# Block sizing from the mean edge count, preparation scratch placed inside the gather buffer, and a finer split of the initial load of x

A Trainium2 kernel in raw Bass, reviewed for correctness before it was run.

## The reference

~~~python
import numpy as np
import jax
import jax.numpy as jnp
def _softmax(x, axis=-1):
    return jax.nn.softmax(x, axis=axis)
def _gelu(x):
    return jax.nn.gelu(x, approximate=True)
def _silu(x):
    return jax.nn.silu(x)
def _sigmoid(x):
    return jax.nn.sigmoid(x)
def _layernorm(x, axis=-1, eps=1e-05):
    m = jnp.mean(x, axis=axis, keepdims=True)
    v = jnp.var(x, axis=axis, keepdims=True)
    return (x - m) / jnp.sqrt(v + eps)
def _scatter_add(tgt, idx, src, axis=0):
    return tgt.at[idx].add(src)
def _segment_sum(src, seg, n):
    return jax.ops.segment_sum(src, seg, n)
kernel_name = 'mk_gnn_preln_d2_gnn_r16_5e939a'
def setup_inputs(seed: int=0):
    np.random.seed(seed)
    _w = jnp.asarray
    def _rec_inputs():
        import jax
        import jax.numpy as jnp
        _gk = jax.random.key(seed)
        x = -0.0003713 + 1 * jax.random.normal(jax.random.fold_in(_gk, 1), (6250, 256), jnp.float32)
        _s = jax.random.randint(jax.random.fold_in(_gk, 2), (50000,), 0, 6250, jnp.int32)
        _d = jax.random.randint(jax.random.fold_in(_gk, 3), (50000,), 0, 6250, jnp.int32)
        _loop = jnp.arange(6250, dtype=jnp.int32)
        src = jnp.concatenate([_s, _d, _loop])
        dst = jnp.concatenate([_d, _s, _loop])
        _o = jnp.argsort(dst, stable=True)
        src = src[_o]
        dst = dst[_o]
        edge_type_8 = jax.random.randint(jax.random.fold_in(_gk, 13), (106250,), 0, 8, jnp.int32)
        return (x, src, dst, edge_type_8)
    x, src, dst, edge_type_8 = _rec_inputs()
    def _L0_gnn_setup():
        import jax, jax.numpy as jnp
        import numpy as np
        N, E, D, R, L = (3125, 15625, 256, 8, 3)
        key = jax.random.key(seed)
        k = jax.random.split(key, 7)
        scale = 1.0 / np.sqrt(D)
        x = jax.random.normal(k[0], (N, D), dtype=jnp.float32)
        edge_index = jax.random.randint(k[1], (2, E), 0, N, dtype=jnp.int64)
        edge_type = jax.random.randint(k[2], (E,), 0, R, dtype=jnp.int64)
        W_rel = jax.random.normal(k[3], (L, R, D, D), dtype=jnp.float32) * scale
        W_root = jax.random.normal(k[4], (L, D, D), dtype=jnp.float32) * scale
        bias = jax.random.normal(k[5], (L, D), dtype=jnp.float32) * 0.02
        return {'x': x, 'edge_index': edge_index, 'edge_type': edge_type, 'W_rel': W_rel, 'W_root': W_root, 'bias': bias}
    _L0_gnn_all = _L0_gnn_setup()
    _L0_gnn_in = {k: v for k, v in _L0_gnn_all.items() if k in ('W_rel', 'W_root', 'bias')}
    del _L0_gnn_all
    def _L1_gnn_setup():
        import jax, jax.numpy as jnp
        import numpy as np
        N_NODES = 6250
        N_EDGES = 200000
        IN_F = 256
        OUT_F = 256
        NEG_SLOPE = 0.2
        key = jax.random.key(seed)
        ks = jax.random.split(key, 8)
        x = jax.random.normal(ks[0], (N_NODES, IN_F), dtype=jnp.float32)
        Wv = jax.random.normal(ks[1], (IN_F, OUT_F), dtype=jnp.float32) / np.sqrt(IN_F)
        bv = jnp.zeros((OUT_F,), dtype=jnp.float32)
        wq = jax.random.normal(ks[2], (OUT_F,), dtype=jnp.float32) / np.sqrt(OUT_F)
        bq = jnp.zeros((), dtype=jnp.float32)
        wk = jax.random.normal(ks[3], (OUT_F,), dtype=jnp.float32) / np.sqrt(OUT_F)
        bk = jnp.zeros((), dtype=jnp.float32)
        src = jax.random.randint(ks[4], (N_EDGES,), 0, N_NODES, dtype=jnp.int32)
        dst = jax.random.randint(ks[5], (N_EDGES,), 0, N_NODES, dtype=jnp.int32)
        return {'x': x, 'Wv': Wv, 'bv': bv, 'wq': wq, 'bq': bq, 'wk': wk, 'bk': bk, 'src': src, 'dst': dst}
    _L1_gnn_all = _L1_gnn_setup()
    _L1_gnn_in = {k: v for k, v in _L1_gnn_all.items() if k in ('Wv', 'bv', 'wq', 'bq', 'wk', 'bk')}
    del _L1_gnn_all
    return {'x': x, 'src': src, 'dst': dst, 'edge_type_8': edge_type_8, 'L0_gnn_W_rel': _L0_gnn_in['W_rel'], 'L0_gnn_W_root': _L0_gnn_in['W_root'], 'L0_gnn_bias': _L0_gnn_in['bias'], 'L1_gnn_Wv': _L1_gnn_in['Wv'], 'L1_gnn_bv': _L1_gnn_in['bv'], 'L1_gnn_wq': _L1_gnn_in['wq'], 'L1_gnn_bq': _L1_gnn_in['bq'], 'L1_gnn_wk': _L1_gnn_in['wk'], 'L1_gnn_bk': _L1_gnn_in['bk']}
def reference(x, src, dst, edge_type_8, L0_gnn_W_rel, L0_gnn_W_root, L0_gnn_bias, L1_gnn_Wv, L1_gnn_bv, L1_gnn_wq, L1_gnn_bq, L1_gnn_wk, L1_gnn_bk):
    import jax
    import jax.numpy as jnp
    def _L0_gnn_ref(x, edge_index, edge_type, W_rel, W_root, bias):
        import jax, jax.numpy as jnp
        import numpy as np
        N, E, D, R, L = (3125, 15625, 256, 8, 3)
        src, dst = (edge_index[0], edge_index[1])
        n_layers = W_rel.shape[0]
        for l in range(n_layers):
            xr = jnp.einsum('nd,rde->rne', x, W_rel[l])
            msg = xr[edge_type, src]
            agg = jax.ops.segment_sum(msg, dst, num_segments=x.shape[0])
            x = jax.nn.relu(agg + x @ W_root[l] + bias[l])
        return x
    def _L1_gnn_ref(x, Wv, bv, wq, bq, wk, bk, src, dst):
        import jax, jax.numpy as jnp
        import numpy as np
        N_NODES = 6250
        N_EDGES = 200000
        IN_F = 256
        OUT_F = 256
        NEG_SLOPE = 0.2
        n = x.shape[0]
        h = x @ Wv + bv
        q = h @ wq + bq
        k = h @ wk + bk
        e = q[src] + k[dst]
        c = jnp.where(e > 0, e, NEG_SLOPE * e)
        m = jax.ops.segment_max(c, dst, num_segments=n)
        ex = jnp.exp(c - m[dst])
        s = jax.ops.segment_sum(ex, dst, num_segments=n)
        attn = ex / s[dst]
        msg = h[src] * attn[:, None]
        out = jax.ops.segment_sum(msg, dst, num_segments=n)
        return out
    edge_index = jnp.stack([src, dst])
    h = jnp.maximum(_layernorm(x, axis=-1), 0.0)
    x = x + _L0_gnn_ref(h, edge_index, edge_type_8, L0_gnn_W_rel, L0_gnn_W_root, L0_gnn_bias)
    h = jnp.maximum(_layernorm(x, axis=-1), 0.0)
    x = x + _L1_gnn_ref(h, L1_gnn_Wv, L1_gnn_bv, L1_gnn_wq, L1_gnn_bq, L1_gnn_wk, L1_gnn_bk, src, dst)
    return x
_drawn_inputs = setup_inputs
def setup_inputs(seed=0):
    import zlib
    import numpy as np
    out = dict(_drawn_inputs(seed))
    spreads = {'L1_gnn_bv': (0.0, 0.8)}
    factors = {'L0_gnn_bias': 8.0, 'L1_gnn_Wv': 4.965, 'L1_gnn_wq': 8.0, 'L1_gnn_wk': 8.0}
    for name, (base, spread) in spreads.items():
        noise = np.random.default_rng([zlib.crc32(name.encode()), seed]).standard_normal(out[name].shape)
        drawn = base * np.exp(spread * noise) if base else spread * noise
        out[name] = jnp.asarray(drawn.astype(out[name].dtype))
    for name, factor in factors.items():
        out[name] = (out[name] * factor).astype(out[name].dtype)
    return out
~~~

## The kernel before

This version passed the check below.

Parts that the change does not touch are left out, as marked.

~~~python
import numpy as np
import concourse.bass as bass
from concourse import mybir
from contextlib import ExitStack
F32 = mybir.dt.float32
I32 = mybir.dt.int32
ALU = mybir.AluOpType
ACT = mybir.ActivationFunctionType
AX = mybir.AxisListType
P = 128
EPS = 1e-5
SLOPE = 0.2
FAR = 1e30
LEAST_MAX = -1e29
def gnn_program(nc, x, src, dst, etype, w_rel, w_root, bias, wv, bv, wq, bq, wk, bk, out):
    N, D = x.shape
    E = src.shape[0]
    L, R = w_rel.shape[0], w_rel.shape[1]
    K = D // P
    NT = (N + P - 1) // P
    LAST = N - (NT - 1) * P
    PAIRS = NT // 2
    assert NT % 2 == 1 and D == K * P and R % 2 == 0
    USES = [PAIRS + 1, PAIRS]
    MEAN = -(-E * P // N)
    CHUNK = 3
    CHUNKS = 2
    assert CHUNKS % 2 == 0
    SLOTS = CHUNK * CHUNKS
    BLOCK = SLOTS * P
    MAXB = -(-E // BLOCK) + 1
    EROWS = 125
    ECOLS = E // EROWS
    assert E == EROWS * ECOLS
    PADROWS = -(-MAXB * BLOCK // (EROWS * ECOLS))
    EPAD = E * (1 + PADROWS)
    G16 = 16
    GCOLS = -(-E // (P * G16))
    NGROUPS = P * GCOLS
    TROWS = NT * P * R
    HROW = D + 4
    TW = R * D
    CW = CHUNK * P
    tables = [nc.dram_tensor(f"table{l}", (TROWS, D), F32, kind="Internal").ap() for l in range(L)]
    tables_by_node = [t.rearrange("(n r) d -> n (r d)", r=R) for t in tables]
    h_table = nc.dram_tensor("h_table", (NT * P, HROW), F32, kind="Internal").ap()
    features = nc.dram_tensor("features", (NT * P, K * P), F32, kind="Internal").ap()
    code_dram = nc.dram_tensor("code_dram", (EPAD,), I32, kind="Internal").ap()
    dst_dram = nc.dram_tensor("dst_dram", (EPAD,), F32, kind="Internal").ap()
    ctx = ExitStack()
    with ctx:
        def sb(name, shape, dt=F32):
            return ctx.enter_context(nc.sbuf_tensor(name, shape, dt))
        def sem(name):
            return ctx.enter_context(nc.semaphore(name))
        def sems(name, n):
            return [sem(f"{name}{k}") for k in range(n)]
        root = sb("root", [P, NT, D])
        gathered = sb("gathered", [P, 2, SLOTS, HROW])
        masks = sb("masks", [P, 2, SLOTS, P])
        weights = sb("weights", [P, K, (R + 1) * D])
        stage = sb("stage", [P, 2, TW])
        code = sb("code", [P, NT + 1, SLOTS], I32)
        local = sb("local", [P, NT + 1, SLOTS])
        index = [sb(f"index{b}", [P, SLOTS], I32) for b in range(2)]
        x_tile = sb("x_tile", [P, 2, D])
        z = sb("z", [P, 2, D])
        xT = sb("xT", [P, 2, K, P])
        first_T = sb("first_T", [P, 2, K, P])
        first_root = sb("first_root", [P, K, D])
        bias_row = sb("bias_row", [P, D])
        wv_sb = sb("wv_sb", [P, K, D])
        bv_row = sb("bv_row", [P, D])
        wq_row = sb("wq_row", [P, D])
        wk_row = sb("wk_row", [P, D])
        bqk = sb("bqk", [P, 2])
        h_row = sb("h_row", [P, 2, HROW])
        product = sb("product", [P, D])
        summed = sb("summed", [P, D])
        key = sb("key", [P, NT + 1])
        far_max = sb("far_max", [P, NT + 1])
        far_sum = sb("far_sum", [P, NT + 1])
        all_sum = sb("all_sum", [P, NT + 1])
        stats = sb("stats", [P, 6])
        mean_var = sb("mean_var", [P, 2])
        std = sb("std", [P, 1])
        rstd = sb("rstd", [P, 1])
        eps = sb("eps", [P, 1])
        credit = sb("credit", [1, 64])
        chunk_max = sb("chunk_max", [P, CHUNKS])
        top = sb("top", [P, 1])
        neg_max = sb("neg_max", [P, 1])
        chunk_sum = sb("chunk_sum", [P, CHUNKS])
        denom = sb("denom", [P, 3])
        ident = sb("ident", [P, P])
        node_row = sb("node_row", [P, P])
        tile_base = sb("tile_base", [P, NT + 1])
        starts = sb("starts", [1, NT], I32)
        extra_blocks = sb("extra_blocks", [1, 1], I32)
        far_code = sb("far_code", [P, SLOTS], I32)
        far_dst = sb("far_dst", [P, SLOTS])
        far_local = sb("far_local", [P, SLOTS])
        scores = [weights[:, b, 0:SLOTS * P] for b in range(2)]
        attn = stage[:, :, :].rearrange("p b w -> p (b w)")[:, 0:SLOTS * P]
        prep = sb("prep", [P, 9000])
        at = [0]
        def room(rows, cols, dt=F32):
            part = prep[0:rows, at[0]:at[0] + cols]
            at[0] += cols
            return part if dt == F32 else part.bitcast(dt)
        src_i, type_i, dst_i = (room(EROWS, ECOLS, I32) for _ in range(3))
        dst_f = room(EROWS, ECOLS)
        at[0] = 0
        groups = room(P, GCOLS * G16)
        least, most = room(P, GCOLS), room(P, GCOLS)
        from_end, from_start = room(P, GCOLS), room(P, GCOLS)
        last_node = room(P, NT)
        meets = room(P, NT * GCOLS).rearrange("p (t g) -> p t g", g=GCOLS)
        other = room(P, NT * GCOLS).rearrange("p (t g) -> p t g", g=GCOLS)
        ends, over_all = room(P, 2 * NT), room(P, 2 * NT)
        start_f, length, top_length = room(1, NT), room(1, NT), room(1, 1)
        block_edges, over = room(1, 64), room(1, 64)
        assert True and at[0] <= 9000
        BOUNDS_STEPS = 10
        SOME = 9
        BESIDE = 0
        MIDDLE = 5
        CREDIT = 1
        CONSTS = 12
        sum_ps = [ctx.enter_context(nc.psum_tensor(f"sum_ps{b}", [P, 512], F32)) for b in range(2)]
        turn_ps = ctx.enter_context(nc.psum_tensor("turn_ps", [P, K, P], F32))
        NB = R // 2 + 1
        bank = [ctx.enter_context(nc.psum_tensor(f"bank{q}", [P, 512], F32)) for q in range(NB)]
        score_ps, attn_ps = bank[0:2], bank[2:4]
        consts_ready = sem("consts_ready")
        prep_step = sem("prep_step")
        prep_dma = sem("prep_dma")
        groups_loaded, numbers_ready = sem("groups_loaded"), sem("numbers_ready")
        bounds_step = sem("bounds_step")
        ends_reduced = sem("ends_reduced")
        starts_ready = sem("starts_ready")
        blocks_loaded = sem("blocks_loaded")
        blocks_local = sem("blocks_local")
        params_loaded = sem("params_loaded")
        weights_loaded = sem("weights_loaded")
        x_first, x_some, x_rest = sem("x_first"), sem("x_some"), sem("x_rest")
        x_loaded = sems("x_loaded", 2)
        stats_ready, mv_ready, rstd_ready = sem("stats_ready"), sem("mv_ready"), sem("rstd_ready")
        std_ready = sem("std_ready")
        z_ready = sems("z_ready", 2)
        turned = sems("turned", 2)
        xT_ready = sems("xT_ready", 2)
        transformed = sems("transformed", 2)
        evacuated = sems("evacuated", NB)
        stored = sems("stored", 2)
        features_stored, features_loaded = sems("features_stored", 2), sems("features_loaded", 2)
        index_ready = sems("index_ready", 2)
        arrived = [sems(f"arrived{b}_", CHUNKS) for b in range(2)]
        mask_ready = sems("mask_ready", 2)
        aggregated = [sems(f"aggregated{b}_", CHUNKS) for b in range(2)]
        summed_ready, residual_ready = sem("summed_ready"), sem("residual_ready")
        h_ready = sems("h_ready", 2)
        h_biased = sems("h_biased", 2)
        dot_ready = sem("dot_ready")
        qk_ready = sems("qk_ready", 2)
        h_stored = sems("h_stored", 2)
        code_shifted = sem("code_shifted")
        others_ready = sems("others_ready", 2)
        masked = sems("masked", 2)
        score_turned = sem("score_turned")
        scored = sems("scored", CHUNKS)
        leaked = sem("leaked")
        max_done = sem("max_done")
        top_ready = sem("top_ready")
        neg_max_ready = sem("neg_max_ready")
        exp_ready = sem("exp_ready")
        attn_turned = sems("attn_turned", CHUNKS)
        attn_ready = sems("attn_ready", CHUNKS)
        denom_step = sem("denom_step")
        out_ready = sems("out_ready", 2)
        out_stored = sems("out_stored", 2)
        far_loaded, far_index, far_arrived, far_localised = (
            sem("far_loaded"), sem("far_index"), sem("far_arrived"), sem("far_localised"))
        far_mask, far_aggregated, far_done = sem("far_mask"), sem("far_aggregated"), sem("far_done")
        f_loaded, f_index, f_arrived, f_localised = (
            sem("f_loaded"), sem("f_index"), sem("f_arrived"), sem("f_localised"))
        f_mask, f_masked, f_turned, f_scored, f_done = (
            sem("f_mask"), sem("f_masked"), sem("f_turned"), sem("f_scored"), sem("f_done"))
        f_top, f_neg, f_exp, f_inverse = sem("f_top"), sem("f_neg"), sem("f_exp"), sem("f_inverse")
        f_back, f_attn, f_aggregated = sem("f_back"), sem("f_attn"), sem("f_aggregated")
        f_sums, f_leaked = sem("f_sums"), sem("f_leaked")
        def settle(eng, *values):
            for value in values:
                if not isinstance(value, int):
# ... lines 195 to 201 left out
        def slot_columns(t, b, c):
            return t[:, b, CHUNK * c:CHUNK * (c + 1), :]
        def columns(t, c):
            return t[:, CW * c:CW * (c + 1)]
        loaded_extra = {}
        def load_extra_blocks(eng):
            eng.wait_ge(blocks_local, 1)
            loaded_extra[eng.engine] = eng.value_load(extra_blocks[0:1, 0:1], min_val=0, max_val=MAXB)
        def extra(eng):
            return loaded_extra[eng.engine]
# ... lines 212 to 226 left out
        def _(pool):
            pool.iota(node_row[:, :], [[1, P]], base=0, channel_multiplier=0,
                      allow_small_or_imprecise_dtypes=True).then_inc(consts_ready, 1)
            pool.iota(tile_base[:, :], [[P, NT + 1]], base=0, channel_multiplier=0,
                      allow_small_or_imprecise_dtypes=True).then_inc(consts_ready, 1)
            pool.memset(ident[:, :], 0.0).then_inc(prep_step, 1)
            steps = [1]
# ... lines 234 to 267 left out
            step(pool.iota(from_end, [[-1, GCOLS]], base=NGROUPS, channel_multiplier=-GCOLS,
                           allow_small_or_imprecise_dtypes=True))
            step(pool.iota(from_start, [[1, GCOLS]], base=1, channel_multiplier=GCOLS,
                           allow_small_or_imprecise_dtypes=True))
            pool.iota(block_edges, [[BLOCK, 64]], base=BLOCK, channel_multiplier=0,
                      allow_small_or_imprecise_dtypes=True).then_inc(numbers_ready, 1)
            pool.wait_ge(bounds_step, BOUNDS_STEPS)
            pool.partition_all_reduce(over_all, ends, P, bass.bass_isa.ReduceOp.max).then_inc(ends_reduced, 1)
# ... lines 276 to 283 left out
            pool.tensor_tensor(local[:, 0:NT, :], local[:, 0:NT, :],
                               tile_base[:, 0:NT].unsqueeze(2).to_broadcast([P, NT, SLOTS]), ALU.subtract
                               ).then_inc(blocks_local, 1)
            load_extra_blocks(pool)
            def gather_tile(l, j, b, table, width):
# ... lines 289 to 291 left out
                for c in range(CHUNKS):
                    settle(pool, CREDIT + use)
                    pool.wait_ge(aggregated[b][c], CREDIT + use)
                    for s in range(CHUNK * c, CHUNK * (c + 1)):
                        pool.indirect_dma_start(
                            gathered[:, b, s, 0:width], None, table,
                            bass.IndirectOffsetOnAxis(ap=index[b][:, s:s + 1], axis=0)).then_inc(arrived[b][c], 16)
            def gather_pass(l, table, width):
# ... lines 300 to 304 left out
            def far_gather(x_done, wait_index, arrives, table, width):
                settle(pool, x_done + 1)
                pool.wait_ge(wait_index, x_done + 1)
                for s in range(SLOTS):
                    pool.indirect_dma_start(
                        gathered[:, 0, s, 0:width], None, table,
                        bass.IndirectOffsetOnAxis(ap=index[0][:, s:s + 1], axis=0)).then_inc(arrives, 16)
            def conv_layer(l):
                wait_tables(l)
                nb = extra(pool)
                with pool.If(nb > 0):
                    further(pool, lambda k, i: far_gather((l * nb + k) * NT + i, far_index, far_arrived,
                                                          tables[l], D))
                    pool.wait_ge(far_done, CREDIT + (l + 1) * nb * NT)
                gather_pass(l, tables[l], D)
            for l in range(L):
                conv_layer(l)
            for b in range(2):
                pool.wait_ge(h_stored[b], 16 * CREDIT + 16 * USES[b])
            nb = extra(pool)
            with pool.If(nb > 0):
                attention_phases(pool, lambda phase, k, i, number, passed: far_gather(
                    number, f_index, f_arrived, h_table, HROW))
                pool.wait_ge(f_done, CREDIT + (2 + nb + nb + nb) * NT)
            gather_pass(L, h_table, HROW)
        @block.sync
        def _(sp):
            def load_weights(l):
                for k in range(K):
                    sp.dma_start(weights[:, k, 0:R * D].rearrange("p (r e) -> p r e", r=R),
                                 w_rel[l, :, k * P:(k + 1) * P, :].rearrange("r p e -> p r e")
                                 ).then_inc(weights_loaded, 16)
                    to = weights[:, k, R * D:(R + 1) * D] if l else first_root[:, k, :]
                    sp.dma_start(to, w_root[l, k * P:(k + 1) * P, :]).then_inc(weights_loaded, 16)
                sp.dma_start(bias_row[:, :], bias[l:l + 1, :].to_broadcast([P, D])).then_inc(weights_loaded, 16)
            def load_x(i, use, b, last=False):
                rows = LAST if last else P
                sp.wait_ge(z_ready[b], CREDIT + use)
                base = (NT - 1) * P if last else i * P
                sp.dma_start(x_tile[0:rows, b, :], x[bass.ds(base, rows), :]).then_inc(x_loaded[b], 16)
            def store_table(l, i, use, b):
                for q in range(R // 2):
                    sp.wait_ge(evacuated[q], CREDIT + NT * l + i + 1)
                sp.dma_start(tables_by_node[l][bass.ds(i * P, P), :], stage[:, b, :]
                             ).then_inc(stored[b], 16)
            def load_start(first, end, arrives):
                sp.dma_start(root[:, first:end, :], x[first * P:end * P, :].rearrange("(n p) d -> p n d", p=P)
                             ).then_inc(arrives, 16)
            load_start(0, 1, x_first)
            load_weights(0)
            load_start(1, SOME, x_some)
            load_start(SOME, NT - 1, x_rest)
            sp.wait_ge(consts_ready, CONSTS)
            sp.dma_start(root[0:LAST, NT - 1, :], x[(NT - 1) * P:N, :]).then_inc(x_rest, 16)
            for row, of in ((bv_row, bv), (wq_row, wq), (wk_row, wk)):
                sp.dma_start(row[:, :], of.unsqueeze(0).to_broadcast([P, D])).then_inc(params_loaded, 16)
            for k, of in enumerate((bq, bk)):
                sp.dma_start(bqk[:, k:k + 1], of.unsqueeze(0).to_broadcast([P, 1])).then_inc(params_loaded, 16)
            for k in range(K):
                sp.dma_start(wv_sb[:, k, :], wv[k * P:(k + 1) * P, :]).then_inc(params_loaded, 16)
            def store_features(i, j, b):
                sp.wait_ge(xT_ready[b], j + 1)
                sp.dma_start(features[bass.ds(i * P, P), :], xT[:, b, :, :].rearrange("p k n -> p (k n)")
                             ).then_inc(features_stored[b], 16)
            def load_features(i, j, b):
                sp.wait_ge(aggregated[b][CHUNKS - 1], CREDIT + j)
                sp.dma_start(first_T[:, b, :, :].rearrange("p k n -> p (k n)"), features[bass.ds(i * P, P), :]
                             ).then_inc(features_loaded[b], 16)
            def before_layers(i, j, b):
                store_features(i, j, b)
                store_table(0, i, j, b)
            over_tiles(sp, before_layers)
            for b in range(2):
                sp.wait_ge(features_stored[b], 16 * CREDIT + 16 * USES[b])
            load_extra_blocks(sp)
            nb = extra(sp)
            def far_load(number, i, k, done, loads):
                sp.wait_ge(done, CREDIT + number)
                start = sp.value_load(starts[0:1, bass.ds(i, 1)], min_val=0, max_val=E)
                at = start + (k + 1) * BLOCK
                sp.dma_start(far_code[:, :], code_dram[bass.ds(at, BLOCK)].rearrange("(p s) -> p s", p=P)
                             ).then_inc(loads, 16)
                sp.dma_start(far_dst[:, :], dst_dram[bass.ds(at, BLOCK)].rearrange("(p s) -> p s", p=P)
                             ).then_inc(loads, 16)
            def far_conv(l):
                with sp.If(nb > 0):
                    further(sp, lambda k, i: far_load((l * nb + k) * NT + i, i, k, far_done, far_loaded))
            for l in range(L - 1):
                for q in range(NB):
                    sp.wait_ge(evacuated[q], CREDIT + NT * (l + 1))
                load_weights(l + 1)
                far_conv(l)
                if l == 0:
                    load_features(0, 0, 0)
                    with sp.Fori(0, PAIRS) as j:
                        load_features(2 * j + 1, j, 1)
                        store_table(1, 2 * j, USES[0] + j, 0)
                        load_features(2 * j + 2, j + 1, 0)
                        store_table(1, 2 * j + 1, USES[1] + j, 1)
# ... lines 404 to 419 left out
            store_h(NT - 3, PAIRS - 1, 0)
            layer_norm_tile(NT - 1, PAIRS, 0, last=True)
            store_h(NT - 2, PAIRS - 1, 1)
            store_h(NT - 1, PAIRS, 0)
# ... lines 424 to 430 left out
            with sp.Fori(0, PAIRS) as j:
                store_out(2 * j, j, 0)
                store_out(2 * j + 1, j, 1)
            store_out(NT - 1, PAIRS, 0, last=True)
            for b in range(2):
                sp.wait_ge(out_stored[b], 16 * CREDIT + 16 * USES[b])
        @block.vector
        def _(dve):
# ... lines 439 to 471 left out
                normalise(root[:, i, :], j, b)
            bounds = [0]
            def step(instruction):
                bounds[0] += 1
                instruction.then_inc(bounds_step, 1)
                dve.wait_ge(bounds_step, bounds[0])
            full_g = [P, NT, GCOLS]
            def per_group(a):
                return a.unsqueeze(1).to_broadcast(full_g)
            def per_tile(a):
                return a.unsqueeze(2).to_broadcast(full_g)
            def group_ranges():
                dve.wait_ge(groups_loaded, 16)
                dve.wait_ge(numbers_ready, 1)
                grouped = groups.rearrange("p (g e) -> p g e", e=G16)
                step(nc.vector.tensor_reduce(least, grouped, AX.X, ALU.min))
                step(nc.vector.tensor_reduce(most, grouped, AX.X, ALU.max))
                step(nc.vector.tensor_scalar(last_node, tile_base[:, 0:NT], float(P - 1), None, ALU.add))
            def reach_start():
                step(nc.vector.tensor_tensor(meets, per_group(most), per_tile(tile_base[:, 0:NT]), ALU.is_ge))
                step(nc.vector.tensor_tensor(other, per_group(least), per_tile(last_node), ALU.is_le))
            def both():
                step(nc.vector.tensor_tensor(meets, meets, other, ALU.mult))
            def end_of(k, number):
                step(nc.vector.tensor_tensor(other, meets, per_group(number), ALU.mult))
                step(nc.vector.tensor_reduce(ends[:, k * NT:(k + 1) * NT], other, AX.X, ALU.max))
            def block_starts():
                assert bounds[0] == BOUNDS_STEPS
                dve.wait_ge(ends_reduced, 1)
                step(nc.vector.tensor_scalar(start_f, over_all[0:1, 0:NT], -float(G16), float(G16 * NGROUPS),
                                             ALU.mult, ALU.add))
                step(nc.vector.tensor_scalar(start_f, start_f, float(E), None, ALU.min))
                step(nc.vector.scalar_tensor_tensor(length, over_all[0:1, NT:2 * NT], float(G16), start_f,
                                                    ALU.mult, ALU.subtract))
                nc.vector.tensor_copy(starts[:, :], start_f).then_inc(starts_ready, 1)
                step(nc.vector.tensor_reduce(top_length, length, AX.X, ALU.max))
                step(nc.vector.tensor_tensor(over, block_edges, top_length.to_broadcast([1, 64]), ALU.is_lt))
                step(nc.vector.tensor_reduce(top_length, over, AX.X, ALU.add))
                nc.vector.tensor_copy(extra_blocks[:, :], top_length).then_inc(starts_ready, 1)
            def before_layers(first, end):
                with dve.Fori(first, end) as j:
                    first_norm(2 * j + 1, j, 1)
                    evacuate(2 * j, j, 0, first=True)
                    first_norm(2 * j + 2, j + 1, 0)
                    evacuate(2 * j + 1, j, 1, first=True)
            dve.wait_ge(x_first, 16)
            first_norm(0, 0, 0)
            dve.wait_ge(weights_loaded, 16 * (2 * K + 1))
            dve.wait_ge(x_some, 16)
            parts = [group_ranges, reach_start, both, lambda: end_of(0, from_end), lambda: end_of(1, from_start),
                     block_starts]
            before_layers(0, 4)
            dve.wait_ge(x_rest, 32)
            for k, part in enumerate(parts):
                part()
                before_layers(4 + 2 * k, 6 + 2 * k)
            before_layers(4 + 2 * len(parts), PAIRS)
            evacuate(NT - 1, PAIRS, 0, first=True)
            load_extra_blocks(dve)
            nb = extra(dve)
            full = [P, SLOTS, P]
            def list_rows(i, b):
                nc.vector.tensor_copy(index[b][:, :], code[:, i, :]).then_inc(index_ready[b], 1)
            def build_mask(i, b, compare):
                nc.vector.tensor_tensor(masks[:, b, :, :], node_row[:, :].unsqueeze(1).to_broadcast(full),
                                        local[:, i, :].unsqueeze(2).to_broadcast(full), compare
                                        ).then_inc(mask_ready[b], 1)
            def far_conv_block(number, i):
                dve.wait_ge(far_loaded, 32 * (number + 1))
                nc.vector.tensor_copy(index[0][:, :], far_code[:, :]).then_inc(far_index, 1)
                nc.vector.tensor_scalar(far_local[:, :], far_dst[:, :], tile_base[:, bass.ds(i, 1)], None, ALU.subtract
                                        ).then_inc(far_localised, 1)
                dve.wait_ge(far_localised, number + 1)
                nc.vector.tensor_tensor(masks[:, 0, :, :], node_row[:, :].unsqueeze(1).to_broadcast(full),
                                        far_local[:, :].unsqueeze(2).to_broadcast(full), ALU.is_equal
                                        ).then_inc(far_mask, 1)
                dve.wait_ge(far_aggregated, number + 1)
                nc.vector.tensor_tensor(root[:, i, :], sum_ps[0][:, 0:D], root[:, i, :], ALU.add
                                        ).then_inc(far_done, 1)
                dve.wait_ge(far_done, CREDIT + number + 1)
            def conv_head(l):
                settle(dve, CREDIT + NT * (l + 1))
                dve.wait_ge(evacuated[NB - 1], CREDIT + NT * (l + 1))
                with dve.If(nb > 0):
                    further(dve, lambda k, i: far_conv_block((l * nb + k) * NT + i, i))
                list_rows(0, 0)
                list_rows(1, 1)
                build_mask(0, 0, ALU.is_equal)
            def conv_tile(l, i, j, b, last):
                use = l * USES[b] + j
                if not last:
                    build_mask(i + 1, 1 - b, ALU.is_equal)
                dve.wait_ge(aggregated[b][CHUNKS - 1], CREDIT + use + 1)
                if not last:
                    list_rows(i + 2, b)
            def to_next_layer(l, i, j, b, last=False):
                conv_tile(l, i, j, b, last)
                use = (l + 1) * USES[b] + j
                dve.wait_ge(turned[b], CREDIT + use)
                nc.vector.tensor_tensor(z[:, b, :], sum_ps[b][:, 0:D], root[:, i, :], ALU.add
                                        ).then_inc(z_ready[b], 1)
                evacuate(i, use, b)
            for l in range(L - 1):
# ... lines 575 to 577 left out
                with dve.Fori(0, PAIRS) as j:
                    to_next_layer(l, 2 * j, j, 0)
                    to_next_layer(l, 2 * j + 1, j, 1)
                to_next_layer(l, NT - 1, PAIRS, 0, last=True)
            conv_head(L - 1)
            dve.wait_ge(params_loaded, 16 * (5 + K))
# ... lines 584 to 608 left out
            with dve.Fori(0, PAIRS) as j:
                to_attention(2 * j, j, 0)
                to_attention(2 * j + 1, j, 1)
            to_attention(NT - 1, PAIRS, 0, last=True)
            for b in range(2):
                dve.wait_ge(turned[b], CREDIT + (L + 1) * USES[b])
# ... lines 615 to 617 left out
            def lower_others(b, s0, s1):
                return nc.vector.scalar_tensor_tensor(
                    masks[:, b, s0:s1, :], masks[:, b, s0:s1, :], -FAR,
                    gathered[:, b, s0:s1, D:D + 1].to_broadcast([P, s1 - s0, P]), ALU.mult, ALU.add)
            def leaky(part):
                return nc.vector.scalar_tensor_tensor(part, part, SLOPE, part, ALU.mult, ALU.max)
            def far_attention_block(phase, k, i, number, passed):
# ... lines 625 to 633 left out
                dve.wait_ge(f_mask, number + 1)
                dve.wait_ge(f_arrived, 16 * SLOTS * (number + 1))
                lower_others(0, 0, SLOTS).then_inc(f_masked, 1)
                dve.wait_ge(f_scored, CREDIT + CHUNKS * (number + 1))
                leaky(scores[0]).then_inc(f_leaked, 1)
# ... lines 639 to 671 left out
            def build_chunk(i, b, c):
                part = slice(CHUNK * c, CHUNK * (c + 1))
                shape = [P, CHUNK, P]
                nc.vector.tensor_tensor(masks[:, b, part, :], node_row[:, :].unsqueeze(1).to_broadcast(shape),
                                        local[:, i, part].unsqueeze(2).to_broadcast(shape), ALU.not_equal
                                        ).then_inc(others_ready[b], 1)
            def score_chunk(i, j, b, c):
                dve.wait_ge(others_ready[b], CHUNKS * j + c + 1)
                dve.wait_ge(arrived[b][c], 16 * CHUNK * (L * USES[b] + j + 1))
                lower_others(b, CHUNK * c, CHUNK * (c + 1)).then_inc(masked[b], 1)
            def leaky_chunk(i, b, c):
                dve.wait_ge(scored[c], CREDIT + i + 1)
# ... lines 684 to 736 left out
        def _(act):
# ... lines 738 to 804 left out
            def attend(i, b, last=False):
                act.wait_ge(neg_max_ready, i + 1)
                for c in range(CHUNKS + 2):
                    if c < CHUNKS:
                        exponentials(b, c)
                    if c >= 2:
                        copy_weights(i, c - 2)
                        if c - 2 >= BESIDE and not last:
                            score_chunk(i + 1, 1 - b, c - 2 - BESIDE)
                if not last:
# ... lines 815 to 818 left out
            with act.Fori(0, PAIRS) as j:
                attend(2 * j, 0)
                attend(2 * j + 1, 1)
            attend(NT - 1, 0, last=True)
        @block.tensor
        def _(pe):
# ... lines 825 to 830 left out
            def transform(step, use, b, banks, first=False):
                if banks[0] == 0:
                    pe.wait_ge(xT_ready[b], use + 1)
                for q in banks:
                    pe.wait_ge(evacuated[q], CREDIT + step)
                    width = min(512, (R + 1) * D - 512 * q)
                    for k in range(K):
                        last = nc.tensor.matmul(bank[q][:, 0:width], xT[:, b, k, :],
                                                weights[:, k, 512 * q:512 * q + width],
                                                start=(k == 0), stop=(k == K - 1))
                    last.then_inc(transformed[b], 2 if first and q == NB - 2 else 1)
            AHEAD = list(range(NB - 2))
            REST = list(range(NB - 2, NB))
            FIRST_REST = REST[:-1]
            turn(0, 0)
            pe.wait_ge(weights_loaded, 16 * (2 * K + 1))
            with pe.Fori(0, PAIRS) as j:
                transform(2 * j, j, 0, AHEAD)
                turn(j, 1)
                transform(2 * j, j, 0, FIRST_REST, first=True)
                transform(2 * j + 1, j, 1, AHEAD)
                turn(j + 1, 0)
                transform(2 * j + 1, j, 1, FIRST_REST, first=True)
            transform(NT - 1, PAIRS, 0, AHEAD + FIRST_REST, first=True)
            load_extra_blocks(pe)
            nb = extra(pe)
            def add_slots(b, lhs, slots, first, last_slot):
                for s in slots:
                    m = nc.tensor.matmul(sum_ps[b][:, 0:D], lhs(s), gathered[:, b, s, 0:D],
                                         start=(s == first), stop=(s == last_slot))
                return m
            def far_conv_block(number):
                pe.wait_ge(far_arrived, 16 * SLOTS * (number + 1))
                pe.wait_ge(far_mask, number + 1)
                add_slots(0, lambda s: masks[:, 0, s, :], range(SLOTS), 0, SLOTS - 1).then_inc(far_aggregated, 1)
            def far_conv(l):
                with pe.If(nb > 0):
                    further(pe, lambda k, i: far_conv_block((l * nb + k) * NT + i))
            def sum_tile(use, b, first_use=None):
# ... lines 870 to 876 left out
                for c in range(CHUNKS):
                    pe.wait_ge(arrived[b][c], 16 * CHUNK * (use + 1))
                    add_slots(b, lambda s: masks[:, b, s, :], range(CHUNK * c, CHUNK * (c + 1)), first_slot,
                              SLOTS - 1).then_inc(aggregated[b][c], 1)
            def to_next_layer(l, i, j, b):
                sum_tile(l * USES[b] + j, b, j if l == 0 else None)
# ... lines 883 to 903 left out
            def turn_scores(b, c):
                for s in range(CHUNK):
                    last = nc.tensor.transpose(score_ps[c % 2][:, s * P:(s + 1) * P], masks[:, b, CHUNK * c + s, :],
                                               ident[:, :])
                return last
            def turn_back(b, c):
                for s in range(CHUNK):
                    at = CW * c + s * P
                    last = nc.tensor.transpose(attn_ps[c % 2][:, s * P:(s + 1) * P], scores[b][:, at:at + P],
                                               ident[:, :])
                return last
            def attn_slot(s):
                return attn[:, s * P:(s + 1) * P]
            def far_attention_block(phase, k, i, number, passed):
# ... lines 918 to 921 left out
                if phase == "apply":
# ... lines 923 to 927 left out
                    pe.wait_ge(f_attn, CREDIT + CHUNKS * (applied + 1))
                    add_slots(0, attn_slot, range(SLOTS), 0, SLOTS - 1).then_inc(f_aggregated, 1)
            for b in range(2):
                pe.wait_ge(h_biased[b], CREDIT + USES[b])
# ... lines 932 to 937 left out
            def add_chunk(i, b, c):
                pe.wait_ge(attn_ready[c], CREDIT + i + 1)
                add_slots(b, attn_slot, range(CHUNK * c, CHUNK * (c + 1)), 0, SLOTS - 1).then_inc(aggregated[b][c], 1)
            def attend(i, j, b, last=False):
                next_j = j if b == 0 else j + 1
                pe.wait_ge(out_ready[b], CREDIT + j)
                for c in range(CHUNKS + 1):
# ... lines 945 to 948 left out
                    if c:
                        add_chunk(i, b, c - 1)
                    if BESIDE <= c < CHUNKS and not last:
                        score_chunk(i + 1, next_j, 1 - b, c - BESIDE)
                if not last:
# ... lines 954 to 957 left out
            with pe.Fori(0, PAIRS) as j:
                attend(2 * j, j, 0)
                attend(2 * j + 1, j, 1)
            attend(NT - 1, PAIRS, 0, last=True)
_INS = ['x', 'src', 'dst', 'edge_type_8', 'L0_gnn_W_rel', 'L0_gnn_W_root', 'L0_gnn_bias', 'L1_gnn_Wv', 'L1_gnn_bv',
        'L1_gnn_wq', 'L1_gnn_bq', 'L1_gnn_wk', 'L1_gnn_bk']
def kernel(**inputs):
# ... lines 965 to 968 left out
    for name in _INS:
        a = np.ascontiguousarray(inputs[name])
        arrays[f"in_{name}_dram"] = a
        args.append(nc.dram_tensor(f"in_{name}_dram", a.shape, mybir.dt.from_np(a.dtype), kind="ExternalInput").ap())
    args.append(nc.dram_tensor("out_0_dram", inputs['x'].shape, F32, kind="ExternalOutput").ap())
# ... lines 974 to 977 left out
~~~

## The change

Each tile's edge block is sized from the mean number of edges per 128 nodes plus one tile of slack, so most tiles fit in one block and extra blocks become the exception. The scratch for edge preparation and block bounds shares memory with `gathered`, which is idle until the first gather, instead of taking its own 36,000 bytes per partition. The first load of x is split again: tiles 1 and 2 get their own DMA and semaphore ahead of the weights, so the first trip of the layer-0 loop can start before tiles 3 to 8 land.

~~~diff
--- before.py
+++ after.py
@@ -23,9 +23,9 @@
     assert NT % 2 == 1 and D == K * P and R % 2 == 0
     USES = [PAIRS + 1, PAIRS]
     MEAN = -(-E * P // N)
     CHUNK = 3
-    CHUNKS = 2
+    CHUNKS = -(-(MEAN + P) // (P * CHUNK))
     assert CHUNKS % 2 == 0
     SLOTS = CHUNK * CHUNKS
     BLOCK = SLOTS * P
     MAXB = -(-E // BLOCK) + 1
@@ -101,9 +101,9 @@
         far_dst = sb("far_dst", [P, SLOTS])
         far_local = sb("far_local", [P, SLOTS])
         scores = [weights[:, b, 0:SLOTS * P] for b in range(2)]
         attn = stage[:, :, :].rearrange("p b w -> p (b w)")[:, 0:SLOTS * P]
-        prep = sb("prep", [P, 9000])
+        prep = gathered[:, :, :, :].rearrange("p b s d -> p (b s d)")
         at = [0]
         def room(rows, cols, dt=F32):
             part = prep[0:rows, at[0]:at[0] + cols]
             at[0] += cols
@@ -119,9 +119,9 @@
         other = room(P, NT * GCOLS).rearrange("p (t g) -> p t g", g=GCOLS)
         ends, over_all = room(P, 2 * NT), room(P, 2 * NT)
         start_f, length, top_length = room(1, NT), room(1, NT), room(1, 1)
         block_edges, over = room(1, 64), room(1, 64)
-        assert True and at[0] <= 9000
+        assert MAXB <= 64 and at[0] <= 2 * SLOTS * HROW
         BOUNDS_STEPS = 10
         SOME = 9
         BESIDE = 0
         MIDDLE = 5
@@ -142,9 +142,9 @@
         blocks_loaded = sem("blocks_loaded")
         blocks_local = sem("blocks_local")
         params_loaded = sem("params_loaded")
         weights_loaded = sem("weights_loaded")
-        x_first, x_some, x_rest = sem("x_first"), sem("x_some"), sem("x_rest")
+        x_first, x_next, x_some, x_rest = sem("x_first"), sem("x_next"), sem("x_some"), sem("x_rest")
         x_loaded = sems("x_loaded", 2)
         stats_ready, mv_ready, rstd_ready = sem("stats_ready"), sem("mv_ready"), sem("rstd_ready")
         std_ready = sem("std_ready")
         z_ready = sems("z_ready", 2)
@@ -350,10 +350,11 @@
             def load_start(first, end, arrives):
                 sp.dma_start(root[:, first:end, :], x[first * P:end * P, :].rearrange("(n p) d -> p n d", p=P)
                              ).then_inc(arrives, 16)
             load_start(0, 1, x_first)
+            load_start(1, 3, x_next)
             load_weights(0)
-            load_start(1, SOME, x_some)
+            load_start(3, SOME, x_some)
             load_start(SOME, NT - 1, x_rest)
             sp.wait_ge(consts_ready, CONSTS)
             sp.dma_start(root[0:LAST, NT - 1, :], x[(NT - 1) * P:N, :]).then_inc(x_rest, 16)
             for row, of in ((bv_row, bv), (wq_row, wq), (wk_row, wk)):
@@ -516,12 +517,14 @@
                     evacuate(2 * j + 1, j, 1, first=True)
             dve.wait_ge(x_first, 16)
             first_norm(0, 0, 0)
             dve.wait_ge(weights_loaded, 16 * (2 * K + 1))
-            dve.wait_ge(x_some, 16)
+            dve.wait_ge(x_next, 16)
             parts = [group_ranges, reach_start, both, lambda: end_of(0, from_end), lambda: end_of(1, from_start),
                      block_starts]
-            before_layers(0, 4)
+            before_layers(0, 1)
+            dve.wait_ge(x_some, 16)
+            before_layers(1, 4)
             dve.wait_ge(x_rest, 32)
             for k, part in enumerate(parts):
                 part()
                 before_layers(4 + 2 * k, 6 + 2 * k)
~~~

## The check

The check is the build for the chip, then a run in the instruction-level simulator with its race detector on. The run must end, and the outputs must be finite and agree with the reference within bounds. The ways it can end:

A. it passes
B. a data race: two accesses to the same memory (SBUF, PSUM or DRAM) that nothing orders, a PSUM bank conflict among them
C. a semaphore race: a wait that different increments can meet, or an increment or clear that is not ordered with a wait and can change what the wait sees
D. deadlock or hang: instructions wait on each other for ever, whether the build finds the cycle, the simulator stops, or the run times out
E. NaN or inf turns up in an output or on the way
F. wrong values: finite, but they differ from the reference by more than the check allows
G. a read of memory that was never written or still holds another tile's data, or an access out of bounds
H. the build refuses the kernel: no space, an operand or instruction that the hardware rules do not allow, or a check of the builder such as low-precision accumulation
I. the chip stops the program with an error

## The review, before the run

**Sizes.** N = 6250, E = 106250, NT = 49, PAIRS = 24 and MEAN = 17·128 = 2176. `CHUNKS` = ceil(2304/384) = 6, which is even, so SLOTS = 18 and BLOCK = 2304. MAXB = 47 + 1 = 48, so `assert MAXB <= 64` holds and `block_edges` covers every possible count.

PADROWS = ceil(110592/106250) = 2, so EPAD = 318750. The furthest far read ends at or below 106250 + 49·2304 = 219146, which is in bounds.

`scores` needs SLOTS·P = 2304 columns, and a row of `weights` is exactly (R+1)·D = 2304. `attn` needs 2304 of the 4096 columns in `stage`. One chunk is 384 fp32, which fits a 512-column bank. PSUM stays at 2 + 1 + 5 tensors.

**SBUF and semaphores.** The large tensors are root 50176, gathered 37440, masks 18432, weights 18432, stage 16384 and code plus local 7200 bytes. With the rest the total is about 172 KB per partition. The Trainium skill's SBUF page gives about 208 KiB usable. Semaphores come to roughly 140, of the 256 on the core, of which some are reserved.

**`prep` inside `gathered`.** The view has 2·18·260 = 9360 columns. The first layout uses 4·850 = 3400. The second uses 832 + 208 + 49 + 5096 + 196 + 99 + 128 = 6608. Both fit.

The last users of the scratch are the DVE steps in `block_starts`. Each `step` waits on `bounds_step`, and the two copies out of it raise `starts_ready`. The gathers are issued by Pool after `load_extra_blocks(pool)`, that is after `blocks_local`. The local block data needs `starts`, so this comes after the bounds. Gathers also wait on `index_ready`, `far_index` or `f_index`, which DVE raises only in `conv_head` or later, after `block_starts`. The exact `starts_ready` wait lies in omitted lines and cannot be read here.

**Wider `scores` and `attn`.** `attn` now reaches into `stage[:, 1, :]`, whose last reader is the layer-2 table store. Pool calls `wait_tables(l)` before the layer-2 gathers, and attention follows their aggregation. `scores` now covers the root weights too; PE last reads them in the layer-2 transforms, long before attention.

**Split load of x.** `load_start(1, 3, x_next)` fills root tiles 1 and 2, and `load_start(3, SOME, x_some)` fills 3 to 8. The ranges are disjoint and cover the old 1 to 8. `before_layers(0, 1)` runs j = 0 only: `first_norm(1)`, `evacuate(0)`, `first_norm(2)`, `evacuate(1)`. It touches tiles 0 to 2, under `x_first` and `x_next`.

`before_layers(1, 4)` normalises tiles 3 to 8 after `dve.wait_ge(x_some, 16)`. The next loop starts at j = 4 with tile 9, after `x_rest` reaches 32. Each of `x_first`, `x_next` and `x_some` has one DMA and a wait for its full 16, so no partial count can meet a wait. SP issues these loads before its first wait, so they close no cycle. Trips still cover j = 0..23 once each with the same `j`, so counts derived from `j` are unchanged.

**Chunk pipeline at six chunks.** In `attend`, PE step c needs `attn_ready[c-1]`, which ACT produces at its step c+1. ACT's score for the next tile at that step is chunk c-1, which PE issued at step c-1. The two alternating banks therefore do not close a wait cycle. `arrived[b][c]` still gets 3·16 per use, matching `16 * CHUNK * (use + 1)`.

**Extra blocks.** Tile counts are about 2176 ± 45 plus 16-alignment, so `nb` is most likely 0, sometimes 1. `If(nb > 0)` separates the two cases. With nb = 1, if every far attention block gathers all its slots, `f_arrived` would climb to about 16·18·245 = 70560, higher than before. That is a residual doubt about counter range.

**Numerics.** The arithmetic is unchanged; only the accumulation grouping is longer, in fp32.

**Least trusted place.** The aliasing of `prep` with `gathered`, because part of its ordering is in unseen lines; next, the use of `MIDDLE` and `credit` with six chunks.

Chances: A 86%, B 5%, C 1%, D 3%, E 1%, F 1%, G 1%, H 2%, I 0%.

Forecast: A

## The result

The version passed the check.

## Which parts matter

Each of these was run through the same check:

- the change without its part at lines 27 to 27 (from `CHUNKS = 2`) of the kernel before: was refused by the build ("IndexError: slice (Some(2550), Some(3400), None) for dimension 1 is out of range [0, 3120] for [128, 3120] /   line 977, in kernel: gnn_program(nc, *args) /   line 112, in gnn_program: dst_f = room(EROWS, ECOLS)")
- the change without its part at lines 520 to 523 (from `dve.wait_ge(x_some, 16)`) of the kernel before: passed the check

## Why

The version passed, so the run ended with no race reported and the outputs agreed with the reference. The change has three parts; the block size and the scratch view are linked, and the split load stands apart.

**Scratch inside `gathered`, capacity.** `CHUNKS = -(-(MEAN + P) // (P * CHUNK))` gives ceil(2304/384) = 6, so SLOTS is 18. The view `gathered[:, :, :, :].rearrange("p b s d -> p (b s d)")` then has 2·18·260 = 9360 columns. The first scratch layout uses 3400 of them and the second 6608.

The run without the CHUNKS part shows the coupling. With `CHUNKS = 2` the view is 2·6·260 = 3120 columns. The fourth `room(EROWS, ECOLS)`, columns 2550 to 3400, does not fit, and the build stops at `dst_f = room(EROWS, ECOLS)`. That line comes before the new `assert MAXB <= 64 and at[0] <= 2 * SLOTS * HROW`. The assert would fail there too, since BLOCK would be 768 and MAXB 140.

**Scratch inside `gathered`, ordering.** In the lines shown, the scratch is last read in `block_starts`, whose two copies raise `starts_ready`. In DVE code order, `block_starts` stands before `conv_head`, where `list_rows` raises `index_ready` and `far_conv_block` raises `far_index`.

On Pool, `load_extra_blocks(pool)` waits on `blocks_local` before any gather is issued. `far_gather` visibly waits on its index semaphore. Pool's own `partition_all_reduce` over the scratch raises `ends_reduced`, which DVE awaits before it continues. A gather issued ahead of these waits could overwrite the scratch while DVE still reads it; that slip was not run. Any wait on `index_ready` in `gather_tile`, and the wait on `starts_ready`, would lie in lines left out.

**Wider aliases.** `scores` now spans all 2304 columns of a `weights` row, where it spanned 768. `attn` spans 2304 columns of `stage` and so crosses from the first 2048-column half into the second. Both sizes fit, and both buffers had served their earlier purpose by the attention stage. The exact waits are partly in lines left out, so the passing run carries this point. The chunk width stays 384, inside a 512-column bank, and per-chunk semaphores such as `scored` and `attn_ready` grow with CHUNKS.

**Split load of x.** `load_start(1, 3, x_next)` and `load_start(3, SOME, x_some)` cover tiles 1 to 8 without overlap. `before_layers(0, 1)` runs one trip, j = 0, and normalises tiles 1 and 2 after `dve.wait_ge(x_next, 16)`. `before_layers(1, 4)` runs j = 1 to 3 and normalises tiles 3 to 8 after `x_some`. Tile 9 follows at j = 4, after `x_rest` has reached 32.

The second left-out run restores `dve.wait_ge(x_some, 16)` and `before_layers(0, 4)`, so no DVE line shown waits on `x_next`. It passed. In that form, as far as the printed lines show, tiles 1 and 2 rest on the waits for `weights_loaded` and `x_some`, whose DMAs SP issued after the `x_next` load. The Trainium skill's DMA page says that a semaphore increment lands only after every earlier write from that SDMA engine. Both loads have 128 partitions outermost, so both should use all 16 engines, and a full count on the later one should cover the earlier one.

Whether the simulator credits that rule is not shown. The run does show that the check's pass did not depend on the split at the consumer. In the version as changed, the direct wait makes the argument unnecessary.

**Not settled.** The value of `nb` on the checked inputs is not shown. A full tile has 2176 edges on average against a block of 2304, so the far path may not have executed. If it did not, its six-chunk counts, including an `f_arrived` total of up to 70560 for `nb` = 1, were not exercised.

## On a chip

If the checked inputs gave `nb` = 0, a chip run on another graph could be the first to execute the far blocks with 18 slots, and nothing shown states the largest value a semaphore may hold against 70560. The exponentials run on ScalarE, whose `exp` the Trainium skill's ScalarE page measures at up to 165 ULP error over [1,2); nothing shown says how the simulator models it.

## The review in hindsight

The forecast was right. The deciding step was the `prep` section: "The view has 2·18·260 = 9360 columns" set against 3400 and 6608, followed by the order from `block_starts` to the first gather. The left-out run confirms that this was the right quantity to compute, since at CHUNKS = 2 the same product is 3120 and the build refuses.

The section on the split load was also sound: disjoint ranges, one DMA per semaphore, full counts awaited, and tiles counted per trip. It did not consider that tiles 1 and 2 may be covered a second time, by the waits on `weights_loaded` and on the later DMA's count. That may be why taking the consumer half out still passed; the run does not show which ordering the simulator credited.

One small flaw is real. "Pool calls `wait_tables(l)` before the layer-2 gathers" closes the `stage` hazard on the name of a helper whose body is not printed, without marking it as unseen, although the review did mark the `starts_ready` wait in that way. The doubt about the counter range was fairly left open, and the pass does not close it.

## What to carry to other kernels

When scratch is moved into a buffer whose size follows a tuning constant, recompute the capacity for each value of that constant: here 6 chunks give 9360 columns, and 2 chunks give 3120 and a refused build. Then find the last scratch access and the first real write of the host buffer, and name the waits between them. When one load is split in two, count which tiles each trip touches and give each part its own full-count wait. A passing run with that wait left out is no proof for a chip: before the wait is spared, name what else orders the loaded data for its reader, since issue order on one queue alone does not.
